# A change to a kernel

A Trainium2 kernel in raw Bass. Each change is traced through the code before it is run; then its result is given, and at the end why.

## The inputs

From the reference program:

~~~python
kernel_name = 'mk_cond_seq_d2_seqx_r4_29a394'
~~~

The reference program's inputs, by name, type and shape:

~~~text
x: float32 [16, 256, 256]
cond_2048: float32 [16, 512]
mask_BxSx1_fk1: float32 [16, 256, 1]
mask_BxS_ik0: int32 [16, 256]
L0_cond_ln_w: float32 [256]
L0_cond_ln_b: float32 [256]
L0_cond_Wq: float32 [256, 256]
L0_cond_bq: float32 [256]
L0_cond_Wk: float32 [256, 256]
L0_cond_bk: float32 [256]
L0_cond_Wv: float32 [256, 256]
L0_cond_bv: float32 [256]
L0_cond_W_emb: float32 [512, 512]
L0_cond_b_emb: float32 [512]
L0_cond_ln2_w: float32 [256]
L0_cond_ln2_b: float32 [256]
L0_cond_W_out: float32 [256, 256]
L0_cond_b_out: float32 [256]
L1_cond_norm_scale: float32 [256]
L1_cond_norm_bias: float32 [256]
L1_cond_Wq: float32 [256, 256]
L1_cond_bq: float32 [256]
L1_cond_Wk: float32 [256, 256]
L1_cond_bk: float32 [256]
L1_cond_Wv: float32 [256, 256]
L1_cond_bv: float32 [256]
L1_cond_film_emb_W: float32 [512, 512]
L1_cond_film_emb_b: float32 [512]
L1_cond_film_norm_scale: float32 [256]
L1_cond_film_norm_bias: float32 [256]
L1_cond_film_out_W: float32 [256, 256]
L1_cond_film_out_b: float32 [256]
~~~

## The kernel

This version passes the check below. Parts that the changes do not touch are left out, as marked.

~~~python
from contextlib import ExitStack
import concourse.bass as bass
from concourse import mybir
P = 128
ACT = mybir.ActivationFunctionType
ALU = mybir.AluOpType
F32 = mybir.dt.float32
F16 = mybir.dt.float16
I32 = mybir.dt.int32
AX_X = mybir.AxisListType.X
EPS = 1e-5
Z_SCALE = 256.0
W_SCALE = 64.0
G_SCALE = 64.0
QKV_SCALE = Z_SCALE * W_SCALE
# ... lines 16 to 20 left out
    def __init__(self, base, front, layer=None):
        self.base, self.front, self.layer = base, front, layer
        self.static = layer is None
# ... lines 24 to 26 left out
        self.index = step.base + k
        self.parity = k % 2
        self.static = step.static
        self.exists = not step.static or 0 <= k < sequences * layers
        self.layer = k // sequences if step.static else step.layer
        self.sequence = self.index - self.layer * sequences
        self.first_two = step.static and k < 2
# ... lines 34 to 36 left out
def two_layers(nc, x, cond_t, mask0_row, mask1_row, mask0_col, mask1_col, identity, indicators,
               columns, rows, w_in, w_emb, w_out, out):
    B, S, D = x.shape
    L = w_in.shape[0]
    TE = w_emb.shape[1]
    T, C, EC = S // P, D // P, TE // P
    DH = (32, 16)
    HEADS = [D // d for d in DH]
    HC = [P // d for d in DH]
    N = T * D
    LAST = B * L
# ... lines 48 to 52 left out
    with ctx:
        def sb(name, shape, dt=F32):
            return ctx.enter_context(nc.sbuf_tensor(name, shape, dt))
        def pair(name, shape, dt=F32):
            return [sb(f"{name}{i}", shape, dt) for i in range(2)]
        def bank(name):
            return ctx.enter_context(nc.psum_tensor(name, [P, 512], F32))
        def sem(name):
            return ctx.enter_context(nc.semaphore(name))
        x_all = sb("x_all", [P, B * N])
# ... lines 63 to 66 left out
        w_raw = [sb(f"w_raw{l}", [P, C * 3 * D]) for l in range(L)]
        wo_raw = [sb(f"wo_raw{l}", [P, C * D]) for l in range(L)]
        bo = 2 * D
        wemb = [sb(f"wemb{l}", [P, EC * 2 * D]) for l in range(L)]
        row_b = [sb(f"row_b{l}", [P, 3 * D]) for l in range(L)]
        w_hi = [sb(f"w_hi{l}", [P, C * 3 * D], F16) for l in range(L)]
        w_lo = [sb(f"w_lo{l}", [P, C * 3 * D], F16) for l in range(L)]
        w_tmp = sb("w_tmp", [P, C * 3 * D])
# ... lines 75 to 84 stand in the diff
        cond_s = sb("cond_s", [P, EC * B])
        cond_t2 = sb("cond_t2", [P, EC * B])
        film = sb("film", [P, 4 * B])
        item_col = [sb(f"item_col{l}", [P, B * 6]) for l in range(L)]
        m0c = sb("m0c", [P, B * T])
        m1c = sb("m1c", [P, B * T], I32)
        m0r = sb("m0r", [B, S])
        m1r = sb("m1r", [B, S], I32)
# ... lines 93 to 106 stand in the diff
        y_rsum, y_n = pair("y_rsum", [P, T * 16]), pair("y_n", [P, N])
        y_stats, y_mv, y_rstd = pair("y_stats", [P, T * 6]), pair("y_mv", [P, T * 2]), pair("y_rstd", [P, T])
        y_nm, y_shift, y_z = pair("y_nm", [P, T]), pair("y_shift", [P, T]), pair("y_z", [P, N])
        icol = pair("icol", [P, 2 * C])
        h, th, g = pair("h", [P, N]), pair("th", [P, N]), pair("g", [P, N])
        g_hi, g_lo = pair("g_hi", [P, N], F16), pair("g_lo", [P, N], F16)
        ps_zk = bank("ps_zk")
        ps_qv = [bank(f"ps_qv{t}") for t in range(T)]
        ps_eo = bank("ps_eo")
        ps_qy = bank("ps_qy")
        ps_att = bank("ps_att")
        ps_y = [bank(f"ps_y{t}") for t in range(T)]
        const_in, cond_in, col_in, mask_in = map(sem, ("const_in", "cond_in", "col_in", "mask_in"))
        w_in_s = [sem(f"w_in{l}") for l in range(L)]
        w_late_in = [sem(f"w_late_in{l}") for l in range(L)]
        x_in = [sem(f"x_in{i}") for i in range(2)]
        m_row_in = [sem(f"m_row_in{i}") for i in range(2)]
        mask_rows_made, mask_rows_out = sem("mask_rows_made"), sem("mask_rows_out")
        ln_b_ready, w_scaled, w_hi_made, w_ready = map(sem, ("ln_b_ready", "w_scaled", "w_hi_made", "w_ready"))
        wo_scaled, wo_hi_made, wo_ready = map(sem, ("wo_scaled", "wo_hi_made", "wo_ready"))
        rows_done, rows_made, rows_scaled, rows_split = map(sem, ("rows_done", "rows_made", "rows_scaled", "rows_split"))
        rows_ready, ck_done, ck_made, ck_ready = map(sem, ("rows_ready", "ck_done", "ck_made", "ck_ready"))
        film_done, film_made, film_mixed, item_col_ready = map(
            sem, ("film_done", "film_made", "film_mixed", "item_col_ready"))
# ... lines 131 to 138 stand in the diff
        q_max_ready, q_sub_ready, v_ready, eq_ready = map(sem, ("q_max_ready", "q_sub_ready", "v_ready", "eq_ready"))
        turned_done, ek_row_ready, eq_t_ready = map(sem, ("turned_done", "ek_row_ready", "eq_t_ready"))
        k_rsum_ready, att_done, att_s_ready, att_t_done, att_t_ready = map(
# ... lines 142 to 149 stand in the diff
        block = ctx.enter_context(nc.Block())
        def wait_apart(engine, item, *waits):
            if not item.static:
                for _, value in waits:
                    engine.compute_val(value)
                engine.wait_ge(waits[0][0], 1)
            for semaphore, value in waits:
                engine.wait_ge(semaphore, value)
        def steps(engine, run):
            for front in range(0, 6):
                run(Step(0, front))
            with engine.Fori(6, B - 1, 2) as r:
                for u in range(2):
                    run(Step(r, u, 0))
            for front in range(B, B + 6):
                run(Step(0, front))
# ... lines 166 to 172 stand in the diff
        def part(tile, i, width=D):
            return tile[:, i * width:(i + 1) * width]
        @block.sync
        def _(sp):
# ... lines 177 to 180 left out
            sp.dma_start(m1r[:, :], mask1_row).then_inc(mask_in, 16)
            sp.dma_start(row_b[0][:, :], rows[0].partition_broadcast(P)).then_inc(w_in_s[0], 16)
            sp.wait_ge(mask_rows_made, L)
            for l in range(L):
# ... lines 185 to 191 stand in the diff
                        sp.wait_ge(k_add_ready, j - 1)
                    row = mask_dram[m.layer, m.sequence] if m.static else mask_dram[m.layer, bass.ds(m.sequence, 1), :].rearrange("a n -> (a n)")
                    sp.dma_start(m_row[p][:, :], row.partition_broadcast(P)).then_inc(m_row_in[p], 16)
                if s.static and s.front == 2:
                    with sp.Fori(2, B - 1, 2) as b:
                        for u in range(2):
                            sp.wait_ge(x_in[u], 8 * b)
                            sp.dma_start(x_all[:, bass.ds((b + u) * N, N)].rearrange("p (a t f) -> p a t f", a=1, t=T),
                                         x_dram[:, bass.ds(b + u, 1)]).then_inc(x_in[u], 16)
                if done.exists and done.layer == 1:
                    sp.wait_ge(x_new, done.index + 1)
# ... lines 203 to 208 left out
        def _(act):
            act.dma_start(x_all[:, 0:N].rearrange("p (t f) -> p t f", t=T), x_dram[:, 0]).then_inc(x_in[0], 16)
            act.dma_start(ident[:, :], identity).then_inc(const_in, 16)
            act.dma_start(head_ind[:, :], indicators).then_inc(const_in, 16)
            act.dma_start(x_all[:, N:2 * N].rearrange("p (t f) -> p t f", t=T), x_dram[:, 1]).then_inc(x_in[1], 16)
# ... lines 214 to 216 left out
            for l in range(L):
                if l:
                    act.dma_start(w_raw[l][:, :].rearrange("p (c n) -> p c n", c=C),
                                  w_in[l].rearrange("(c p) n -> p c n", p=P)).then_inc(w_in_s[l], 16)
                    act.dma_start(row_b[l][:, :], rows[l].partition_broadcast(P)).then_inc(w_in_s[l], 16)
# ... lines 222 to 226 left out
            nc.scalar.activation(cond_t2[:, :], cond[:, :], ACT.Tanh, scale=0.5).then_inc(cond_tanh, 1)
            def z_high(a):
                j, p = a.index, a.parity
                act.wait_ge(zt_done, j + 1)
                if not a.first_two:
                    act.wait_ge(qv_done[T - 1], j - 1)
                nc.scalar.activation(z_hi[p][:, :], ps_zk[:, :], ACT.Copy, scale=Z_SCALE).then_inc(z_hi_ready, 1)
            def exps_turned(a):
                j, p = a.index, a.parity
                act.wait_ge(turned_done, j + 1)
                if not a.first_two:
                    act.wait_ge(y_done, j - 1)
                nc.scalar.activation(ek_row[p][:, :], ps_eo[:, :], ACT.Copy).then_inc(ek_row_ready, 1)
                nc.scalar.activation(eq_t[p][:, :], ps_qy[:, :], ACT.Copy).then_inc(eq_t_ready, 1)
            def exp_k(a):
                j, p = a.index, a.parity
                act.wait_ge(k_neg_ready, j + 1)
                if not a.first_two:
                    act.wait_ge(turned_done, j - 1)
                    act.wait_ge(k_rsum_ready, j - 1)
                for c in range(C):
                    last = nc.scalar.activation(part(ek[p], c), part(k_neg[p], c), ACT.Exp, scale=-1.0,
                                                bias=k_neg_max[p][:, c:c + 1], accum_out=k_sum[p][:, c:c + 1])
                last.then_inc(ek_ready, 1)
            def exp_q(a):
                j, p = a.index, a.parity
                act.wait_ge(q_sub_ready, T * j + T)
                if not a.first_two:
                    act.wait_ge(turned_done, j - 1)
                nc.scalar.activation(eq[p][:, :], q_sub[p][:, :], ACT.Exp, scale=1.0 / QKV_SCALE).then_inc(eq_ready, 1)
            def condition(a):
                j, p = a.index, a.parity
                act.wait_ge(yzt_done, j + 1)
# ... lines 260 to 262 left out
                for c in range(C):
                    last = nc.scalar.activation(part(h[p], c), part(ps_qy, c), ACT.Identity,
                                                scale=icol[p][:, 2 * c:2 * c + 1], bias=icol[p][:, 2 * c + 1:2 * c + 2])
                last.then_inc(h_ready, 1)
                act.wait_ge(h_ready, j + 1)
                nc.scalar.activation(th[p][:, :], h[p][:, :], ACT.Tanh, scale=0.5).then_inc(th_ready, 1)
            def g_high(a):
                j, p = a.index, a.parity
                act.wait_ge(g_ready, j + 1)
                if not a.first_two:
                    act.wait_ge(o_done, j - 1)
                nc.scalar.activation(g_hi[p][:, :], g[p][:, :], ACT.Copy, scale=G_SCALE).then_inc(g_hi_ready, 1)
            def att_turned(a):
                j, p = a.index, a.parity
                act.wait_ge(att_t_done, j - B + 1)
# ... lines 278 to 298 stand in the diff
            pool.wait_ge(neg_half_made, 1)
            def indicators_in_place():
                pool.wait_ge(const_in, 32)
                first = 0
                for l in range(L):
                    for p in range(2):
                        for c in range(C):
                            base = c * (P + HC[l]) + P
# ... lines 307 to 318 stand in the diff
                    pool.wait_ge(ck_ready, a.layer + 1)
                free = [] if a.first_two else [(k_neg_ready, j - 1)]
                wait_apart(pool, a, (m_row_in[p], 8 * (j - p) + 16), *free)
                for c in range(C):
                    last = pool.tensor_scalar(part(k_add[p], c), m_row[p][:, :], ck[a.layer][:, c:c + 1], 1.0,
                                              ALU.add, ALU.mult)
                last.then_inc(k_add_ready, 1)
            def v_columns(a):
# ... lines 327 to 329 left out
                if not a.first_two:
                    pool.wait_ge(v_ready, T * (j - 1))
                first = a.sequence * 6 + 2 * C
                pool.tensor_copy(vcol[p][:, :], item_col[a.layer][:, bass.ds(first, T)]).then_inc(vcol_ready, 1)
            def ab_columns(a):
                j, p = a.index, a.parity
                if a.starts_layer:
                    pool.wait_ge(item_col_ready, a.layer + 1)
                if not a.first_two:
                    pool.wait_ge(h_ready, j - 1)
                pool.tensor_copy(icol[p][:, :], item_col[a.layer][:, bass.ds(a.sequence * 6, 2 * C)])\
# ... lines 341 to 359 stand in the diff
                    k_addend(m)
# ... lines 361 to 369 stand in the diff
            vec = nc.vector
            def constants():
                vec.memset(neg_half[:, :], -0.5).then_inc(neg_half_made, 1)
                vec.memset(sel_q[:, :], 0.0)
                vec.memset(sel_o[:, :], 0.0).then_inc(sel_cleared, 1)
                dve.wait_ge(sel_cleared, 1)
                for r in (0, 32):
                    vec.memset(sel_q[r:r + 1, :], Z_SCALE)
# ... lines 378 to 407 left out
            def layer_weights(l):
# ... lines 409 to 411 left out
                W = 3 * D
# ... lines 413 to 419 left out
                vec.tensor_tensor(w_lo[l][:, :], w_tmp[:, :], w_hi[l][:, :], ALU.subtract).then_inc(w_ready, 1)
            def out_weights(l):
                dve.wait_ge(w_late_in[l], 32)
                dve.wait_ge(w_ready, l + 1)
                vec.tensor_scalar(w_tmp[:, 0:C * D], wo_raw[l][:, :], W_SCALE, None, ALU.mult).then_inc(wo_scaled, 1)
# ... lines 425 to 427 left out
                vec.tensor_tensor(wo_lo[l][:, :], w_tmp[:, 0:C * D], wo_hi[l][:, :], ALU.subtract).then_inc(wo_ready, 1)
            def k_bias(l, bank):
                dve.wait_ge(ck_done, l + 1)
                vec.tensor_tensor(ck[l][:, :], bank[:, 0:C], col[:, 18 * l + 4:18 * l + 6], ALU.add).then_inc(ck_made, 1)
                dve.wait_ge(ck_made, l + 1)
                vec.tensor_scalar(ck[l][:, :], ck[l][:, :], QKV_SCALE, None, ALU.mult).then_inc(ck_ready, 1)
            def row_biases(l, bank):
# ... lines 435 to 451 stand in the diff
                vec.scalar_tensor_tensor(cond_s[:, :], cond_t2[:, :], 1.0, cond[:, :], ALU.add, ALU.mult)\
                   .then_inc(cond_silu, 1)
            def film_columns(l, bank, first):
                base = 18 * l
                dve.wait_ge(film_done, l + 1)
                if l:
                    dve.wait_ge(item_col_ready, l)
                for e in range(2 * C):
                    last = vec.tensor_scalar(film[:, e * B:(e + 1) * B], bank[:, first + e * B:first + (e + 1) * B], 0.5,
                                             col[:, base + 6 + e:base + 7 + e], ALU.mult, ALU.add)
                last.then_inc(film_made, 1)
                dve.wait_ge(film_made, l + 1)
                it = item_col[l][:, :].rearrange("p (b k) -> p k b", k=6)
                for c in range(C):
                    l2w, l2b = col[:, base + 10 + c:base + 11 + c], col[:, base + 12 + c:base + 13 + c]
                    vec.tensor_scalar(it[:, 2 * c, :], film[:, c * B:(c + 1) * B], 1.0, l2w, ALU.add, ALU.mult)
                    last = vec.tensor_scalar(it[:, 2 * c + 1, :], film[:, c * B:(c + 1) * B], 1.0, l2b, ALU.add, ALU.mult)
                last.then_inc(film_mixed, 1)
                dve.wait_ge(film_mixed, l + 1)
                for c in range(C):
# ... lines 472 to 478 stand in the diff
                else:
                    dve.wait_ge(x_new, j - B + 1)
# ... lines 481 to 502 stand in the diff
                vec.scalar_tensor_tensor(z_lo[p][:, :], ps_zk[:, :], Z_SCALE, z_hi[p][:, :], ALU.mult, ALU.subtract)\
                   .then_inc(z_lo_ready, 1)
            def k_shift(a):
                j, p = a.index, a.parity
                free = [] if a.first_two else [(ek_ready, j - 1)]
                wait_apart(dve, a, (k_done, j + 1), (k_add_ready, j + 1), *free)
                for c in range(C):
                    last = vec.tensor_tensor_reduce(out=part(k_neg[p], c), in0=part(ps_zk, c), in1=part(k_add[p], c),
# ... lines 511 to 538 stand in the diff
                    dve.wait_ge(y_done, j - 1)
                for c in range(C):
                    base = c * (P + HC[l])
                    dst = att_e[l][p][:, base:base + P] if l == 0 else part(att_s[p], c, P)
# ... lines 543 to 563 stand in the diff
                j, p = a.index, a.parity
                dve.wait_ge(y_n_ready, j + 1)
# ... lines 566 to 578 stand in the diff
                vec.scalar_tensor_tensor(g[p][:, :], th[p][:, :], 1.0, h[p][:, :], ALU.add, ALU.mult).then_inc(g_ready, 1)
            def g_low(a):
                j, p = a.index, a.parity
                dve.wait_ge(g_hi_ready, j + 1)
                vec.scalar_tensor_tensor(g_lo[p][:, :], g[p][:, :], G_SCALE, g_hi[p][:, :], ALU.mult, ALU.subtract)\
                   .then_inc(g_lo_ready, 1)
            def residual(a):
                j = a.index
                dve.wait_ge(o_done, j + 1)
                xs = x_all[:, bass.ds(a.sequence * N, N)]
                vec.scalar_tensor_tensor(xs, ps_eo[:, :], 1.0 / OUT_SCALE, xs, ALU.mult, ALU.add).then_inc(x_new, 1)
            constants()
            ln_bias(0)
# ... lines 592 to 638 stand in the diff
            mm, turn = nc.tensor.matmul, nc.tensor.transpose
            W = 3 * D
            def row_bias_products(l, bank):
# ... lines 642 to 648 stand in the diff
                last.then_inc(rows_done, 1)
# ... lines 650 to 656 stand in the diff
                                  ln_b[l][:, c * P:c * P + 1], start=(c == 0), stop=(c == C - 1))
                last.then_inc(ck_done, 1)
            def film_products(l, bank, first):
                pe.wait_ge(w_late_in[l], 32)
# ... lines 661 to 668 left out
            def turn_z(a):
                j, p = a.index, a.parity
                pe.wait_ge(z_ready, j + 1)
                if not (a.static and a.index == 0):
                    pe.wait_ge(k_neg_ready, j)
                for c in range(C):
                    for t in range(T):
                        last = turn(ps_zk[:, c * S + t * P:c * S + (t + 1) * P],
                                    z[p][:, t * D + c * P:t * D + (c + 1) * P], ident[:, :])
                last.then_inc(zt_done, 1)
            def project_k(a):
# ... lines 680 to 683 left out
                for d in range(C):
                    n = 0
                    for c in range(C):
                        for w, zz in ((w_hi, z_hi), (w_hi, z_lo), (w_lo, z_hi)):
                            last = mm(part(ps_zk, d), w[l][:, c * W + d * P:c * W + (d + 1) * P], part(zz[p], c),
# ... lines 689 to 709 stand in the diff
                pe.wait_ge(ek_ready, j + 1)
                if not a.first_two:
                    pe.wait_ge(x_new, j - 1)
                for t in range(T):
                    for c in range(C):
                        turn(ps_eo[:, t * D + c * P:t * D + (c + 1) * P],
                             ek[p][:, c * S + t * P:c * S + (t + 1) * P], ident[:, :])
                pe.wait_ge(eq_ready, j + 1)
# ... lines 718 to 723 left out
                last.then_inc(turned_done, 1)
            def attend(a):
                j, p, l = a.index, a.parity, a.layer
                pe.wait_ge(ek_row_ready, j + 1)
# ... lines 728 to 736 stand in the diff
                        pe.wait_ge(att_t_ready, j - B)
                    else:
                        pe.wait_ge(att_s_ready, j)
                for c in range(C):
                    for t in range(T):
                        last = mm(part(ps_att, c, P), ek_row[p][:, t * D + c * P:t * D + (c + 1) * P],
                                  v[p][:, t * D + c * P:t * D + (c + 1) * P], start=(t == 0), stop=(t == T - 1))
                last.then_inc(att_done, 1)
            def turn_att(a):
                j, p = a.index, a.parity
                pe.wait_ge(att_s_ready, j + 1)
                for c in range(C):
                    last = turn(part(ps_att, C + c, P), part(att_s[p], c, P), ident[:, :])
                last.then_inc(att_t_done, 1)
            def attention_out(a):
                j, p, l = a.index, a.parity, a.layer
                E = P + HC[l]
                pe.wait_ge(eq_t_ready, j + 1)
                if l == 0:
                    pe.wait_ge(att_s_ready, j + 1)
                else:
                    pe.wait_ge(att_t_ready, j - B + 1)
                if a.static and a.index == 0:
                    pe.wait_ge(ind_made, 1)
                    pe.wait_ge(film_made, 1)
                else:
                    pe.wait_ge(y_n_ready, j)
                for t in range(T):
                    for c in range(C):
                        last = mm(part(ps_y[t], c, E), eq_t[p][:, c * S + t * P:c * S + (t + 1) * P],
                                  part(att_e[l][p], c, E), start=True, stop=True)
                last.then_inc(y_done, 1)
            def turn_y(a):
                j, p = a.index, a.parity
                pe.wait_ge(y_z_ready, j + 1)
# ... lines 772 to 777 left out
                last.then_inc(yzt_done, 1)
            def project_out(a):
                j, p, l = a.index, a.parity, a.layer
                pe.wait_ge(g_lo_ready, j + 1)
                if a.starts_layer:
                    pe.wait_ge(wo_ready, l + 1)
                if a.next_exists:
                    pe.wait_ge(ek_row_ready, j + 2)
                for t in range(T):
                    n = 0
                    for c in range(C):
                        for gg, w in ((g_hi, wo_hi), (g_hi, wo_lo), (g_lo, wo_hi)):
# ... lines 790 to 796 stand in the diff
            pe.wait_ge(const_in, 32)
            def step(s):
                tz, pr, aa, o = (at(s, back) for back in range(1, 5))
                if pr.exists:
                    project_k(pr)
                if aa.exists:
                    turn_exps(aa)
                if pr.exists:
                    project_qv(pr, 0)
                if o.exists:
# ... lines 807 to 827 stand in the diff
def kernel(**inputs):
    import numpy as np
    import concourse.bacc as bacc
    from concourse.bass_utils import run_bass_kernel_spmd as run
    f = {n: np.asarray(a) for n, a in inputs.items()}
    P, B, S = 128, f["x"].shape[0], f["x"].shape[1]
    names = [dict(lw="L0_cond_ln_w", lb="L0_cond_ln_b", q="L0_cond_Wq", bq="L0_cond_bq", k="L0_cond_Wk", bk="L0_cond_bk",
                  v="L0_cond_Wv", bv="L0_cond_bv", e="L0_cond_W_emb", be="L0_cond_b_emb", l2w="L0_cond_ln2_w",
                  l2b="L0_cond_ln2_b", o="L0_cond_W_out", bo="L0_cond_b_out"),
             dict(lw="L1_cond_norm_scale", lb="L1_cond_norm_bias", q="L1_cond_Wq", bq="L1_cond_bq", k="L1_cond_Wk",
                  bk="L1_cond_bk", v="L1_cond_Wv", bv="L1_cond_bv", e="L1_cond_film_emb_W", be="L1_cond_film_emb_b",
                  l2w="L1_cond_film_norm_scale", l2b="L1_cond_film_norm_bias", o="L1_cond_film_out_W",
                  bo="L1_cond_film_out_b")]
# ... lines 841 to 868 left out
~~~

## The check

Each version is built for the chip and then run in the instruction-level simulator with its race detector on. The run must end, and the outputs must be finite and agree with the reference within bounds. A version can fail by a data race, a semaphore race, a deadlock, NaN or inf, wrong values, a read of memory that it has not written, or a refusal by the build. The simulator fills memory that was never written with NaN and refuses most reads of bytes that still belong to an earlier tile.

## Change 1, to the kernel above

~~~diff
--- before.py
+++ after.py
@@ -75,10 +75,9 @@
         wo_hi = [sb(f"wo_hi{l}", [P, C * D], F16) for l in range(L)]
         wo_lo = [sb(f"wo_lo{l}", [P, C * D], F16) for l in range(L)]
         ln_b = [sb(f"ln_b{l}", [P, C * P]) for l in range(L)]
-        cv = [sb(f"cv{l}", [P, D]) for l in range(L)]
         ck = [sb(f"ck{l}", [P, C]) for l in range(L)]
-        bias_hi_lo = [sb(f"bias_hi_lo{l}", [64, 2 * D], F16) for l in range(L)]
-        bias_tmp = sb("bias_tmp", [64, 4 * D])
+        bias_hi_lo = [sb(f"bias_hi_lo{l}", [64, 3 * D], F16) for l in range(L)]
+        bias_row, bias_tmp = sb("bias_row", [64, 3 * D]), sb("bias_tmp", [64, 3 * D])
         sel_q = sb("sel_q", [64, P], F16)
         sel_o = sb("sel_o", [64, P], F16)
         cond = sb("cond", [P, EC * B])
@@ -93,14 +92,13 @@
         m_add = [sb(f"m_add{l}", [B, S]) for l in range(L)]
         neg_half = sb("neg_half", [P, T])
         x_stats, x_mv, x_rstd = pair("x_stats", [P, T * 6]), pair("x_mv", [P, T * 2]), pair("x_rstd", [P, T])
-        x_ve, y_ve = pair("x_ve", [P, T]), pair("y_ve", [P, T])
+        x_ve, y_ve, x_nm, x_shift = (pair(n, [P, T]) for n in ("x_ve", "y_ve", "x_nm", "x_shift"))
         z, z_hi, z_lo = pair("z", [P, N]), pair("z_hi", [P, N], F16), pair("z_lo", [P, N], F16)
         m_row, k_add = pair("m_row", [P, S]), pair("k_add", [P, C * S])
         k_neg, k_neg_max, k_sum = pair("k_neg", [P, C * S]), pair("k_neg_max", [P, C]), pair("k_sum", [P, C])
         ek, ek_row = pair("ek", [P, C * S]), pair("ek_row", [P, N])
         q_max, q_sub, eq = pair("q_max", [P, T * 16]), pair("q_sub", [P, N]), pair("eq", [P, N])
         eq_t, v = pair("eq_t", [P, C * S]), pair("v", [P, N])
-        v_sum = pair("v_sum", [P, T])
         vcol = pair("vcol", [P, T])
         k_rsum, att_s = pair("k_rsum", [P, C]), pair("att_s", [P, C * P])
         att_e = [pair(f"att_e{l}_", [P, C * (P + HC[l])]) for l in range(L)]
@@ -131,8 +129,8 @@
         cond_tanh, cond_silu, vmask_made = map(sem, ("cond_tanh", "cond_silu", "vmask_made"))
         neg_half_made, sel_cleared, sel_made, ind_made, block_mask_made = map(
             sem, ("neg_half_made", "sel_cleared", "sel_made", "ind_made", "block_mask_made"))
-        x_bn, x_stats_ready, x_ve_ready, x_rstd_ready, z_ready = map(
-            sem, ("x_bn", "x_stats_ready", "x_ve_ready", "x_rstd_ready", "z_ready"))
+        x_bn, x_stats_ready, x_powered, x_shift_ready, z_ready = map(
+            sem, ("x_bn", "x_stats_ready", "x_powered", "x_shift_ready", "z_ready"))
         zt_done, z_hi_ready, z_lo_ready = map(sem, ("zt_done", "z_hi_ready", "z_lo_ready"))
         k_done, k_add_ready, k_neg_ready, ek_ready = map(sem, ("k_done", "k_add_ready", "k_neg_ready", "ek_ready"))
         qv_done = [sem(f"qv{t}_done") for t in range(T)]
@@ -142,8 +140,8 @@
             sem, ("k_rsum_ready", "att_done", "att_s_ready", "att_t_done", "att_t_ready"))
         y_done, y_rsum_ready, y_n_ready, y_bn, y_stats_ready = map(
             sem, ("y_done", "y_rsum_ready", "y_n_ready", "y_bn", "y_stats_ready"))
-        y_ve_ready, y_rstd_ready, y_shift_ready, y_z_ready, yzt_done = map(
-            sem, ("y_ve_ready", "y_rstd_ready", "y_shift_ready", "y_z_ready", "yzt_done"))
+        y_powered, y_shift_ready, y_z_ready, yzt_done = map(
+            sem, ("y_powered", "y_shift_ready", "y_z_ready", "yzt_done"))
         vcol_ready, icol_ready, h_ready, th_ready, g_ready, g_hi_ready, g_lo_ready = map(
             sem, ("vcol_ready", "icol_ready", "h_ready", "th_ready", "g_ready", "g_hi_ready", "g_lo_ready"))
         o_done, x_new, out_out = map(sem, ("o_done", "x_new", "out_out"))
@@ -166,7 +164,7 @@
             with engine.Fori(B + 6, LAST - 1, 2) as r:
                 for u in range(2):
                     run(Step(r, u, 1))
-            for front in range(LAST, LAST + 6):
+            for front in range(LAST, LAST + 4):
                 run(Step(0, front))
         def at(step, back):
             return Item(step, back, B, L)
@@ -185,7 +183,7 @@
                 sp.dma_start(mask_dram[l], m_add[l][:, :]).then_inc(mask_rows_out, 16)
             sp.wait_ge(mask_rows_out, 16 * L)
             def step(s):
-                m, done = at(s, 1), at(s, 5)
+                m, done = at(s, 1), at(s, 4)
                 if m.exists:
                     j, p = m.index, m.parity
                     if not m.first_two:
@@ -278,21 +276,45 @@
                 dst = att_e[1][p][:, :].rearrange("p (c n) -> p c n", c=C)[:, :, 0:P]
                 nc.scalar.activation(dst, ps_att[:, C * P:2 * C * P].rearrange("p (c n) -> p c n", c=C), ACT.Copy)\
                   .then_inc(att_t_ready, 1)
+            def normalise(a):
+                j, p = a.index, a.parity
+                act.wait_ge(x_shift_ready, j + 1)
+                if not a.first_two:
+                    act.wait_ge(zt_done, j - 1)
+                for t in range(T):
+                    last = nc.scalar.activation(part(z[p], t), x_all[:, bass.ds(a.sequence * N + t * D, D)], ACT.Identity,
+                                                scale=x_rstd[p][:, t:t + 1], bias=x_shift[p][:, t:t + 1])
+                last.then_inc(z_ready, 1)
+            def v_masked(a, t):
+                j, p = a.index, a.parity
+                act.wait_ge(q_sub_ready, T * j + t + 1)
+                if t == 0:
+                    act.wait_ge(vcol_ready, j + 1)
+                    if not a.first_two:
+                        act.wait_ge(att_done, j - 1)
+                nc.scalar.activation(part(v[p], t), ps_qv[t][:, D:2 * D], ACT.Copy, scale=vcol[p][:, t:t + 1])\
+                  .then_inc(v_ready, 1)
             def step(s):
                 tz, pr, aa, o = at(s, 1), at(s, 2), at(s, 3), at(s, 4)
+                if tz.exists:
+                    normalise(tz)
                 if aa.exists:
                     exps_turned(aa)
                 if pr.exists:
                     exp_k(pr)
                 if o.exists:
                     condition(o)
-                    g_high(o)
+                if pr.exists:
+                    v_masked(pr, 0)
                 if aa.exists and aa.layer == 1:
                     att_turned(aa)
+                if o.exists:
+                    g_high(o)
                 if tz.exists:
                     z_high(tz)
                 if pr.exists:
                     exp_q(pr)
+                    v_masked(pr, 1)
             steps(act, step)
         @block.gpsimd
         def _(pool):
@@ -307,12 +329,19 @@
                             last = pool.tensor_copy(att_e[l][p][:, base:base + HC[l]], head_ind[:, first:first + HC[l]])
                     first += HC[l]
                 last.then_inc(ind_made, 1)
+            def scale_and_shift(a, mv, ve, nm, rstd, shift, powered, done):
+                j, p = a.index, a.parity
+                pool.tensor_scalar(ve[p][:, :], mv[p][:, 1:2 * T:2], EPS, 1.0, ALU.add, ALU.mult)
+                pool.tensor_scalar(nm[p][:, :], mv[p][:, 0:2 * T:2], -1.0, 0.0, ALU.mult, ALU.add).then_inc(powered, 1)
+                pool.wait_ge(powered, 2 * j + 1)
+                pool.tensor_tensor(rstd[p][:, :], ve[p][:, :], neg_half[:, :], ALU.pow).then_inc(powered, 1)
+                pool.wait_ge(powered, 2 * j + 2)
+                pool.tensor_tensor(shift[p][:, :], nm[p][:, :], rstd[p][:, :], ALU.mult).then_inc(done, 1)
             def x_scale(a):
                 j, p = a.index, a.parity
-                pool.wait_ge(x_ve_ready, j + 1)
-                if not a.first_two:
-                    pool.wait_ge(z_ready, j - 1)
-                pool.tensor_tensor(x_rstd[p][:, :], x_ve[p][:, :], neg_half[:, :], ALU.pow).then_inc(x_rstd_ready, 1)
+                free = [] if a.first_two else [(z_ready, j - 1)]
+                wait_apart(pool, a, (x_stats_ready, j + 1), *free)
+                scale_and_shift(a, x_mv, x_ve, x_nm, x_rstd, x_shift, x_powered, x_shift_ready)
             def k_addend(a):
                 j, p = a.index, a.parity
                 if a.starts_layer:
@@ -341,19 +370,19 @@
                     .then_inc(icol_ready, 1)
             def y_normalise(a):
                 j, p = a.index, a.parity
-                pool.wait_ge(y_ve_ready, j + 1)
-                if not a.first_two:
-                    pool.wait_ge(yzt_done, j - 1)
-                pool.tensor_tensor(y_rstd[p][:, :], y_ve[p][:, :], neg_half[:, :], ALU.pow).then_inc(y_rstd_ready, 1)
-                pool.wait_ge(y_rstd_ready, j + 1)
-                pool.tensor_tensor(y_shift[p][:, :], y_nm[p][:, :], y_rstd[p][:, :], ALU.mult).then_inc(y_shift_ready, 1)
+                free = [] if a.first_two else [(yzt_done, j - 1)]
+                wait_apart(pool, a, (y_stats_ready, j + 1), *free)
+                scale_and_shift(a, y_mv, y_ve, y_nm, y_rstd, y_shift, y_powered, y_shift_ready)
                 wait_apart(pool, a, (y_shift_ready, j + 1))
                 for t in range(T):
                     last = pool.tensor_scalar(part(y_z[p], t), part(y_n[p], t), y_rstd[p][:, t:t + 1],
                                               y_shift[p][:, t:t + 1], ALU.mult, ALU.add)
                 last.then_inc(y_z_ready, 1)
             def step(s):
-                f, m, nm = at(s, 0), at(s, 1), at(s, 3)
+                f, m, o = at(s, 0), at(s, 1), at(s, 4)
+                if o.exists:
+                    y_normalise(o)
+                    ab_columns(o)
                 if f.exists:
                     x_scale(f)
                 if m.exists:
@@ -361,9 +390,6 @@
                     v_columns(m)
                 if s.static and s.front == 1:
                     indicators_in_place()
-                if nm.exists:
-                    ab_columns(nm)
-                    y_normalise(nm)
             steps(pool, step)
         @block.vector
         def _(dve):
@@ -435,17 +461,14 @@
                 dve.wait_ge(rows_done, l + 1)
                 if l:
                     dve.wait_ge(rows_ready, l)
-                vec.tensor_tensor(cv[l][:, :], bank[:, D:2 * D], row_b[l][:, D:2 * D], ALU.add)
-                vec.tensor_tensor(bias_tmp[:, 0:D], bank[0:64, 0:D], row_b[l][0:64, 0:D], ALU.add).then_inc(rows_made, 1)
+                vec.tensor_tensor(bias_row[:, 0:2 * D], bank[0:64, :], row_b[l][0:64, 0:2 * D], ALU.add)
+                vec.tensor_copy(bias_row[:, 2 * D:3 * D], row_b[l][0:64, bo:bo + D]).then_inc(rows_made, 1)
                 dve.wait_ge(rows_made, l + 1)
-                vec.tensor_scalar(cv[l][:, :], cv[l][:, :], QKV_SCALE, None, ALU.mult)
-                vec.tensor_scalar(bias_tmp[:, D:2 * D], bias_tmp[:, 0:D], W_SCALE, None, ALU.mult)
-                vec.tensor_scalar(bias_tmp[:, 2 * D:3 * D], row_b[l][0:64, bo:bo + D], W_SCALE, None, ALU.mult)\
-                   .then_inc(rows_scaled, 1)
+                vec.tensor_scalar(bias_tmp[:, :], bias_row[:, :], W_SCALE, None, ALU.mult).then_inc(rows_scaled, 1)
                 dve.wait_ge(rows_scaled, l + 1)
-                vec.tensor_copy(bias_hi_lo[l][:, :], bias_tmp[:, D:3 * D]).then_inc(rows_split, 1)
+                vec.tensor_copy(bias_hi_lo[l][:, :], bias_tmp[:, :]).then_inc(rows_split, 1)
                 dve.wait_ge(rows_split, l + 1)
-                vec.tensor_tensor(bias_hi_lo[l][32:64, :], bias_tmp[32:64, D:3 * D], bias_hi_lo[l][32:64, :],
+                vec.tensor_tensor(bias_hi_lo[l][32:64, :], bias_tmp[32:64, :], bias_hi_lo[l][32:64, :],
                                   ALU.subtract).then_inc(rows_ready, 1)
             def silu_cond():
                 dve.wait_ge(cond_tanh, 1)
@@ -472,7 +495,7 @@
                     last = vec.tensor_tensor(it[:, 2 * c + 1, :], it[:, 2 * c + 1, :],
                                              film[:, (C + c) * B:(C + c + 1) * B], ALU.add)
                 last.then_inc(item_col_ready, 1)
-            def stats(a):
+            def x_statistics(a):
                 j, p = a.index, a.parity
                 if a.layer == 0:
                     dve.wait_ge(x_in[p], 8 * (j - p) + 16)
@@ -481,22 +504,13 @@
                 for t in range(T):
                     last = vec.bn_stats(x_stats[p][:, 6 * t:6 * t + 6], x_all[:, bass.ds(a.sequence * N + t * D, D)])
                 last.then_inc(x_bn, 1)
-                wait_apart(dve, a, (x_bn, j + 1))
+            def x_aggregate(a):
+                j, p = a.index, a.parity
+                free = [] if a.first_two else [(x_shift_ready, j - 1)]
+                wait_apart(dve, a, (x_bn, j + 1), *free)
                 for t in range(T):
                     last = vec.bn_aggr(x_mv[p][:, 2 * t:2 * t + 2], x_stats[p][:, 6 * t:6 * t + 6])
                 last.then_inc(x_stats_ready, 1)
-                dve.wait_ge(x_stats_ready, j + 1)
-                vec.tensor_scalar(x_ve[p][:, :], x_mv[p][:, 1:2 * T:2], EPS, None, ALU.add).then_inc(x_ve_ready, 1)
-            def normalise(a):
-                j, p = a.index, a.parity
-                dve.wait_ge(x_rstd_ready, j + 1)
-                if not a.first_two:
-                    dve.wait_ge(zt_done, j - 1)
-                for t in range(T):
-                    last = vec.tensor_scalar(part(z[p], t), x_all[:, bass.ds(a.sequence * N + t * D, D)],
-                                             x_mv[p][:, 2 * t:2 * t + 1], x_rstd[p][:, t:t + 1],
-                                             ALU.subtract, ALU.mult)
-                last.then_inc(z_ready, 1)
             def z_low(a):
                 j, p = a.index, a.parity
                 dve.wait_ge(z_hi_ready, j + 1)
@@ -511,28 +525,27 @@
                                                     scale=-1.0 / QKV_SCALE, scalar=BIG, op0=ALU.add, op1=ALU.min,
                                                     accum_out=k_neg_max[p][:, c:c + 1])
                 last.then_inc(k_neg_ready, 1)
-            def q_shift_and_v(a, t):
+            def q_maximum(a, t):
                 j, p, l = a.index, a.parity, a.layer
                 dve.wait_ge(qv_done[t], j + 1)
-                if t == 0:
-                    dve.wait_ge(vcol_ready, j + 1)
-                    if not a.first_two:
-                        dve.wait_ge(eq_ready, j - 1)
-                        dve.wait_ge(att_done, j - 1)
+                q = ps_qv[t][:, 0:D].rearrange("p (h d) -> p h d", d=DH[l])
+                vec.tensor_reduce(q_max[p][:, t * 16:t * 16 + HEADS[l]], q, AX_X, ALU.max).then_inc(q_max_ready, 1)
+            def q_shift(a, t):
+                j, p, l = a.index, a.parity, a.layer
+                dve.wait_ge(q_max_ready, T * j + t + 1)
+                if t == 0 and not a.first_two:
+                    dve.wait_ge(eq_ready, j - 1)
                 q = ps_qv[t][:, 0:D].rearrange("p (h d) -> p h d", d=DH[l])
                 q_m = q_max[p][:, t * 16:t * 16 + HEADS[l]]
-                vec.tensor_reduce(q_m, q, AX_X, ALU.max).then_inc(q_max_ready, 1)
-                vec.tensor_tensor_reduce(out=part(v[p], t), in0=ps_qv[t][:, D:2 * D], in1=cv[l][:, :],
-                                         scale=vcol[p][:, t:t + 1], scalar=0.0, op0=ALU.add, op1=ALU.add,
-                                         accum_out=v_sum[p][:, t:t + 1]).then_inc(v_ready, 1)
-                dve.wait_ge(q_max_ready, T * j + t + 1)
                 vec.tensor_tensor(part(q_sub[p], t).rearrange("p (h d) -> p h d", d=DH[l]), q,
                                   q_m.unsqueeze(2).to_broadcast([P, HEADS[l], DH[l]]), ALU.subtract)\
                    .then_inc(q_sub_ready, 1)
+            def k_sums(a):
+                j, p = a.index, a.parity
+                dve.wait_ge(ek_ready, j + 1)
+                vec.reciprocal(k_rsum[p][:, :], k_sum[p][:, :]).then_inc(k_rsum_ready, 1)
             def att_scale(a):
                 j, p, l = a.index, a.parity, a.layer
-                dve.wait_ge(ek_ready, j + 1)
-                vec.reciprocal(k_rsum[p][:, :], k_sum[p][:, :]).then_inc(k_rsum_ready, 1)
                 dve.wait_ge(k_rsum_ready, j + 1)
                 dve.wait_ge(att_done, j + 1)
                 if not a.first_two:
@@ -543,21 +556,27 @@
                     last = vec.scalar_tensor_tensor(dst, part(ps_att, c, P), k_rsum[p][:, c:c + 1],
                                                     block_mask[l][:, :], ALU.mult, ALU.mult)
                 last.then_inc(att_s_ready, 1)
+            def y_views(a):
+                W = P + HC[a.layer]
+                y = [ps_y[t][:, 0:C * W].rearrange("p (c n) -> p c n", c=C) for t in range(T)]
+                r = [y_rsum[a.parity][:, t * 16:t * 16 + HEADS[a.layer]].rearrange("p (c n) -> p c n", c=C)
+                     for t in range(T)]
+                return [v[:, :, 0:P] for v in y], [v[:, :, P:W] for v in y], r
+            def y_sums(a):
+                dve.wait_ge(y_done, a.index + 1)
+                _, sums, r = y_views(a)
+                for t in range(T):
+                    last = vec.reciprocal(r[t], sums[t])
+                last.then_inc(y_rsum_ready, 1)
             def y_divide(a):
                 j, p, l = a.index, a.parity, a.layer
-                W = P + HC[l]
-                dve.wait_ge(y_done, j + 1)
-                r = [y_rsum[p][:, t * 16:t * 16 + HEADS[l]].rearrange("p (c n) -> p c n", c=C) for t in range(T)]
-                y = [ps_y[t][:, 0:C * W].rearrange("p (c n) -> p c n", c=C) for t in range(T)]
-                for t in range(T):
-                    last = vec.reciprocal(r[t], y[t][:, :, P:W])
-                last.then_inc(y_rsum_ready, 1)
+                y, _, r = y_views(a)
                 dve.wait_ge(y_rsum_ready, j + 1)
                 if not a.first_two:
                     dve.wait_ge(y_z_ready, j - 1)
                 for t in range(T):
                     last = vec.tensor_tensor(part(y_n[p], t).rearrange("p (c h d) -> p c h d", c=C, d=DH[l]),
-                                             y[t][:, :, 0:P].rearrange("p c (h d) -> p c h d", d=DH[l]),
+                                             y[t].rearrange("p c (h d) -> p c h d", d=DH[l]),
                                              r[t].unsqueeze(3).to_broadcast([P, C, HC[l], DH[l]]), ALU.mult)
                 last.then_inc(y_n_ready, 1)
             def y_statistics(a):
@@ -566,13 +585,12 @@
                 for t in range(T):
                     last = vec.bn_stats(y_stats[p][:, 6 * t:6 * t + 6], part(y_n[p], t))
                 last.then_inc(y_bn, 1)
+            def y_aggregate(a):
+                j, p = a.index, a.parity
                 wait_apart(dve, a, (y_bn, j + 1))
                 for t in range(T):
                     last = vec.bn_aggr(y_mv[p][:, 2 * t:2 * t + 2], y_stats[p][:, 6 * t:6 * t + 6])
                 last.then_inc(y_stats_ready, 1)
-                dve.wait_ge(y_stats_ready, j + 1)
-                vec.tensor_scalar(y_nm[p][:, :], y_mv[p][:, 0:2 * T:2], -1.0, None, ALU.mult)
-                vec.tensor_scalar(y_ve[p][:, :], y_mv[p][:, 1:2 * T:2], EPS, None, ALU.add).then_inc(y_ve_ready, 1)
             def gate(a):
                 j, p = a.index, a.parity
                 dve.wait_ge(th_ready, j + 1)
@@ -592,47 +610,57 @@
             mask_rows()
             layer_weights(0)
             def step(s):
-                f, tz, pr, aa, o, done = (at(s, back) for back in range(6))
-                if done.exists:
-                    residual(done)
+                f, tz, pr, aa, o = (at(s, back) for back in range(5))
                 if pr.exists:
                     k_shift(pr)
                 if f.exists:
-                    stats(f)
+                    x_statistics(f)
+                if aa.exists:
+                    k_sums(aa)
+                if f.exists:
+                    x_aggregate(f)
                 if s.static and s.front == 0:
                     k_bias(0, ps_y[0])
                     row_biases(0, ps_att)
                     block_masks()
                     value_masks()
                 if pr.exists:
-                    q_shift_and_v(pr, 0)
+                    q_maximum(pr, 0)
+                    q_shift(pr, 0)
                 if aa.exists:
                     att_scale(aa)
                 if o.exists:
                     gate(o)
+                if pr.exists:
+                    q_maximum(pr, 1)
+                if o.exists:
                     g_low(o)
-                if pr.exists:
-                    q_shift_and_v(pr, 1)
-                if f.exists:
-                    normalise(f)
+                if aa.exists:
+                    y_sums(aa)
+                if pr.exists:
+                    q_shift(pr, 1)
+                if aa.exists:
+                    y_divide(aa)
                 if tz.exists:
                     z_low(tz)
                 if aa.exists:
-                    y_divide(aa)
                     y_statistics(aa)
+                if o.exists:
+                    residual(o)
+                if aa.exists:
+                    y_aggregate(aa)
                 if s.static and s.front == 2:
                     silu_cond()
                     out_weights(0)
                     film_columns(0, ps_y[0], 0)
-                if s.static and s.front == 3:
                     layer_weights(1)
                     ln_bias(1)
+                if s.static and s.front == 3:
+                    row_biases(1, ps_att)
                 if s.static and s.front == 4:
-                    row_biases(1, ps_att)
-                if s.static and s.front == 5:
                     k_bias(1, ps_att)
+                    film_columns(1, ps_att, 64)
                     out_weights(1)
-                    film_columns(1, ps_att, 64)
             steps(dve, step)
         @block.tensor
         def _(pe):
@@ -642,7 +670,7 @@
                 pe.wait_ge(w_in_s[l], 32)
                 pe.wait_ge(ln_b_ready, l + 1)
                 if l:
-                    pe.wait_ge(att_s_ready, 2)
+                    pe.wait_ge(att_s_ready, 1)
                 for c in range(C):
                     last = mm(bank[:, :], ln_b[l][:, c * P:(c + 1) * P], w_raw[l][:, c * W + D:(c + 1) * W],
                               start=(c == 0), stop=(c == C - 1))
@@ -650,7 +678,7 @@
             def k_bias_products(l, bank):
                 if l:
                     pe.wait_ge(rows_ready, l + 1)
-                    pe.wait_ge(att_s_ready, 3)
+                    pe.wait_ge(att_s_ready, 2)
                 for d in range(C):
                     for c in range(C):
                         last = mm(bank[:, d:d + 1], w_raw[l][:, c * W + d * P:c * W + (d + 1) * P],
@@ -689,21 +717,23 @@
                                       start=(n == 0), stop=(n == 3 * C - 1))
                             n += 1
                 last.then_inc(k_done, 1)
-            def project_qv(a, t):
+            def project_qv(a, t, between=None):
                 j, p, l = a.index, a.parity, a.layer
                 if a.starts_layer and t == 0:
                     pe.wait_ge(rows_ready, l + 1)
                     pe.wait_ge(sel_made, 1)
                 if not (a.static and a.index == 0):
-                    pe.wait_ge(q_sub_ready, T * (j - 1) + t + 1)
+                    pe.wait_ge(v_ready, T * (j - 1) + t + 1)
                 n = 0
                 for c in range(C):
                     for zz, w in ((z_hi, w_hi), (z_hi, w_lo), (z_lo, w_hi)):
                         last = mm(ps_qv[t][:, :], zz[p][:, c * S + t * P:c * S + (t + 1) * P], w[l][:, c * W + D:(c + 1) * W],
                            start=(n == 0), stop=(n == 3 * C - 1))
                         if n == 0:
-                            mm(ps_qv[t][:, 0:D], sel_q[:, :], bias_hi_lo[l][:, 0:D], start=False, stop=False)
+                            mm(ps_qv[t][:, :], sel_q[:, :], bias_hi_lo[l][:, 0:2 * D], start=False, stop=False)
                         n += 1
+                    if c == 0 and between:
+                        between()
                 last.then_inc(qv_done[t], 1)
             def turn_exps(a):
                 j, p = a.index, a.parity
@@ -728,9 +758,9 @@
                 pe.wait_ge(v_ready, T * j + T)
                 if a.static and a.index == 0:
                     pe.wait_ge(rows_ready, 1)
+                elif a.static and a.index == 1:
+                    pe.wait_ge(rows_ready, 2)
                 elif a.static and a.index == 2:
-                    pe.wait_ge(rows_ready, 2)
-                elif a.static and a.index == 3:
                     pe.wait_ge(item_col_ready, 2)
                 if not (a.static and a.index == 0):
                     if a.after_layer1:
@@ -790,7 +820,7 @@
                             mm(part(ps_eo, t), gg[p][:, c * S + t * P:c * S + (t + 1) * P], part(w[l], c),
                                start=(n == 0), stop=False)
                             n += 1
-                    last = mm(part(ps_eo, t), sel_o[:, :], bias_hi_lo[l][:, D:2 * D], start=False, stop=True)
+                    last = mm(part(ps_eo, t), sel_o[:, :], bias_hi_lo[l][:, 2 * D:3 * D], start=False, stop=True)
                 last.then_inc(o_done, 1)
             row_bias_products(0, ps_att)
             k_bias_products(0, ps_y[0])
@@ -807,21 +837,22 @@
                     turn_y(o)
                 if aa.exists:
                     attend(aa)
-                if pr.exists:
-                    project_qv(pr, 1)
-                if aa.exists and aa.layer == 1:
+                turns = aa.exists and aa.layer == 1
+                if pr.exists:
+                    project_qv(pr, 1, (lambda: turn_att(aa)) if turns else None)
+                elif turns:
                     turn_att(aa)
+                if aa.exists:
+                    attention_out(aa)
                 if tz.exists:
                     turn_z(tz)
+                if o.exists:
+                    project_out(o)
                 if s.static and s.front == 2:
                     film_products(0, ps_y[0], 0)
-                if aa.exists:
-                    attention_out(aa)
-                if o.exists:
-                    project_out(o)
+                if s.static and s.front == 3:
+                    row_bias_products(1, ps_att)
                 if s.static and s.front == 4:
-                    row_bias_products(1, ps_att)
-                if s.static and s.front == 5:
                     k_bias_products(1, ps_att)
                     film_products(1, ps_att, 64)
             steps(pe, step)
~~~

### Trace

1. The diff, in order.
- Buffers: `cv`, `v_sum` removed; `bias_hi_lo` becomes [64, 3D]; `bias_row` added, `bias_tmp` becomes [64, 3D]; `x_nm`, `x_shift` pairs added.
- Semaphores: `x_ve_ready`, `x_rstd_ready`, `y_ve_ready`, `y_rstd_ready` removed; `x_powered`, `x_shift_ready`, `y_powered` added.
- Tail: `range(LAST, LAST + 4)`; SP's `done` at back 4.
- ACT: gains `normalise` and `v_masked`; `g_high` moves after `att_turned`.
- Pool: `scale_and_shift`; `y_normalise` and `ab_columns` at back 4, first in the step.
- DVE: row biases rewritten; statistics, q and y work split; `residual` at back 4; layer-1 preparation one step or so earlier.
- PE: `project_qv` waits on `v_ready` and takes `between`; 512-wide bias matmul; `turn_z` and the layer-1 products move; `attend` constants shift.

2. Tail. The deepest item is now back 4. The last item LAST-1 is `o` at front LAST+3, which is the last value of `range(LAST, LAST + 4)`. SP's `done` at back 4 is the item whose `residual(o)` runs in the same DVE step, and it waits `x_new >= done.index + 1`. The first loop at front 6 has `o` = 2 and the second at B+6 has `o` = B+2, so layers and the `first_two` exemption stay right. SP issues `m`'s row before that wait, so the wait only delays the next step's mask row.

3. Row biases. D=256 follows from C=2 and the 512-wide bank. `bank` holds q in 0:256 and v in 256:512, since the weights are columns D to 3D. `bias_row[:, 0:2 * D]` adds bank and `row_b`; the copy adds the output bias at 2D:3D. Both precede `rows_made`, and DVE's FIFO puts the add before the copy that increments. The new operands are one PSUM input and SBUF elsewhere, on 64 partitions: legal. The hi half fills rows 0-63, then rows 32-63 become the low half, and `sel_q` picks rows 0 and 32 at `Z_SCALE`. So ps_qv gets 64·256·bias = `QKV_SCALE`·bias in the v columns, which the old `cv` added. `v_masked` multiplies by `vcol`: the same value. The bias matmul comes after the `start` one in the same bank, so it accumulates. For l=1 the `rows_ready` wait frees `bias_row` and `bias_tmp`. `project_out` reads 2D:3D, where the output bias now lies.

4. x normalisation, item j. `bn_aggr` fills `x_mv`, then `x_stats_ready` = j+1. Pool makes `ve`, then `nm` with `powered` 2j+1, waits that, makes `rstd` with 2j+2, waits that, makes `shift`. Item 0: waits 1, 2; item 1: 3, 4; item 6: 13, 14. Only Pool increments it, in order. Is `ve` covered by `nm`'s increment? Each Q7 core takes its own 16 partitions in order, and completion needs all eight cores, so yes. The result x·rstd − mean·rstd is the old formula.

5. Reuse in that chain. `x_mv[p]`: `x_aggregate` waits `x_shift_ready >= j - 1`, so Pool's item j-2 has finished reading. `x_rstd`, `x_shift`: Pool waits `z_ready >= j - 1`, the ACT read of j-2. `z[p]`: ACT waits `zt_done >= j - 1`. x_all reaches ACT through DVE's x_in or x_new wait, then x_stats_ready and x_shift_ready; the same item's residual comes only after PE work that follows z_ready. All closed.

6. y chain. `y_mv[p]` is rewritten by `y_aggregate(j)` with no wait of its own on Pool. Can Pool still be reading j-2's? `y_divide(j)` on DVE earlier waited `y_z_ready >= j - 1`, and Pool's item j-2 raised that after reading `mv`. Closed. Pool's read of `y_n` follows `y_stats_ready`, later on DVE than `y_n_ready`. The `yzt_done` wait covers y_z.

7. ps_qv. Readers are now DVE (`q_maximum`, `q_shift`) and ACT (`v_masked`); by the Trainium skill's PSUM page two engines on one bank and quadrant collide, reads included. ACT waits `q_sub_ready >= T * j + t + 1`, the last DVE read of bank t. PE's next write waits `v_ready >= T * (j - 1) + t + 1`; ACT raises v_ready in order (item 0: 1, 2; item 1: 3, 4). So neither pair meets. `v[p]` is guarded by `att_done >= j - 1`, `vcol` by the Pool wait `v_ready, T * (j - 1)`, `q_sub` by `eq_ready`. `q_max` is touched by DVE alone, and its read waits `q_max_ready`. A Copy with a [P, 1] scale reads PSUM and writes SBUF: pointer scales are an ACT feature.

8. Step order, middle step s. PE: project_k(pr), turn_exps(aa), qv0, turn_y(o), attend(aa), qv1 with turn_att, attention_out, turn_z, project_out.
- `turn_att` inside qv1 waits `att_s_ready`; DVE reaches `att_scale` after k_shift, x_statistics, k_sums, x_aggregate and q_shift(0), which need, beside DVE's own counts, only project_k, ek_ready, earlier Pool work, qv0, `x_in` and an earlier `eq_ready`. No need of qv1.
- DVE `gate(o)` needs ACT `condition(o)`, which needs turn_y and Pool's columns; ACT runs it before v_masked(0).
- DVE `g_low` needs `g_high`, after `att_turned`, after turn_att, which PE issues without waiting on g.
- DVE `y_sums` needs attention_out: eq_t_ready from early ACT, att_t_ready from `att_turned`, y_n_ready of the prior item.
- ACT `z_high` needs turn_z, whose waits are z_ready (first on ACT) and k_neg_ready (first on DVE).
- `exp_q` needs q_shift(1), which lies after y_sums; neither needs exp_q.
- residual needs project_out: g_lo_ready and ek_row_ready, both earlier. Pool's first work needs the previous step's y_aggregate; x_scale needs this step's early x_aggregate.
No cycle in the printed lines.

9. ps_eo. turn_exps(j) waits `x_new >= j - 1`, meaning residual of j-2, now in the step before. project_out(j-1) comes later in the step behind `ek_row_ready >= j + 1`. No reader is overwritten.

10. ps_att in the prologue. Step 3: attend(0), att_scale(0), then row_bias_products(1) behind `att_s_ready, 1`; DVE's row_biases(1) at its end. attend(1) in step 4 waits `rows_ready, 2`. k_bias_products(1) waits `att_s_ready, 2` and rows_ready 2; attend(2) in step 5 waits `item_col_ready, 2`, raised after k_bias(1) and film_columns(1). PE's need of `ln_b_ready` 2 is met at DVE's step 2. film_products(1) writes ps_att while k_bias(1) may read it; the waits in lines 661 to 668 are left out, and the pair was adjacent before too, so nothing printed decides it. In layer 1, turn_att writes the upper half after att_scale's read, and attend of the next item waits `att_t_ready, j - B`.

11. ps_y[0] and weights. film_products(0) stays in step 2, where aa and o do not exist, so the moved calls change nothing; attention_out(0) waits `film_made, 1`. w_tmp users keep the order layer_weights(0), out_weights(0), layer_weights(1), out_weights(1). Lines 409 to 419 are left out in part. out_weights(1) ends step 4, and project_out(B) comes much later behind `wo_ready`.

12. Space: bias_hi_lo +1 KiB, bias_row +3, bias_tmp −1, cv −2: about +1 KiB a partition, the small tiles nearly cancelling. The total cannot be formed.

13. Weighing. No fault was found. The riskiest new access is ACT's read of ps_qv beside DVE's, closed by `act.wait_ge(q_sub_ready, T * j + t + 1)` and PE's `v_ready` wait. The remaining doubt is in the lines left out around film_products, layer_weights and condition. The forecast is a pass.

Verdict before the run: it passes the check (chance of passing: 82 in 100).

### Result

The version passed the check.

## Why change 1 passed

A near version failed with a data race:

~~~text
PsumBankConflict: PSUM bank conflict (core 0): Activation READ(ps_qv0) and the earlier DVE READ(ps_qv0) both use PSUM bank 1, partitions 0-31, and nothing orders them: the earlier instruction is DVE instruction #46 and engine Activation is only synchronized with DVE instructions through #41.
Prior Instruction I-1601 : DVE TensorReduce wait:S[qv0_done]>=1 out=[dt.float32@q_max0_set:[[32, 128], [1, 8]]] in=[dt.float32@ps_qv0_set:[[512, 128], [32, 8], [1, 32]]] op=AluOpType.max axis=AxisListType.X  update:S[q_max_ready]++1
[cut]
~~~

From that version to this one:

~~~diff
--- before.py
+++ after.py
@@ -288,5 +288,5 @@
             def v_masked(a, t):
                 j, p = a.index, a.parity
-                act.wait_ge(qv_done[t], j + 1)
+                act.wait_ge(q_sub_ready, T * j + t + 1)
                 if t == 0:
                     act.wait_ge(vcol_ready, j + 1)
@@ -311,10 +311,9 @@
                 if o.exists:
                     g_high(o)
-                if pr.exists:
-                    v_masked(pr, 1)
                 if tz.exists:
                     z_high(tz)
                 if pr.exists:
                     exp_q(pr)
+                    v_masked(pr, 1)
             steps(act, step)
         @block.gpsimd
@@ -725,5 +724,4 @@
                     pe.wait_ge(sel_made, 1)
                 if not (a.static and a.index == 0):
-                    pe.wait_ge(q_sub_ready, T * (j - 1) + t + 1)
                     pe.wait_ge(v_ready, T * (j - 1) + t + 1)
                 n = 0
@@ -845,6 +843,4 @@
                 elif turns:
                     turn_att(aa)
-                if s.static and s.front == 2:
-                    film_products(0, ps_y[0], 0)
                 if aa.exists:
                     attention_out(aa)
@@ -853,4 +849,6 @@
                 if o.exists:
                     project_out(o)
+                if s.static and s.front == 2:
+                    film_products(0, ps_y[0], 0)
                 if s.static and s.front == 3:
                     row_bias_products(1, ps_att)
~~~

The easiest place to break was `ps_qv[t]`. The change gives these banks a second reading engine: `q_maximum` and `q_shift` on DVE, `v_masked` on ACT. The rule is on the Trainium skill's PSUM page and in the message: two engines may not use one bank and quadrant at once, reads included.

`act.wait_ge(q_sub_ready, T * j + t + 1)` keeps them apart. DVE raises that count on its last read of bank t, after waiting for `qv_done[t]` and `q_max_ready`, so the wait also covers PE's write.

The near version had `act.wait_ge(qv_done[t], j + 1)` there. The message names DVE #46, a TensorReduce waiting `qv0_done` >= 1: `q_maximum`. An Activation read of `ps_qv0` was synchronised with DVE only through #41. The printed part names no Activation instruction; `v_masked` is likely, since its wait is the changed line and no other printed ACT line reads `ps_qv`. PE's increment released both readers and ordered neither.

The same wait allows PE's shorter guard. `v_ready` at `T * (j - 1) + t + 1` now implies that DVE has finished with bank t, so the separate `q_sub_ready` wait could go. Dropping it under the near version's ACT wait is not run.

On a chip. No chip run of this version is shown, and a pass in the simulator leaves that open.

The trace in hindsight. The forecast was right. Step 7 decided it: it names both readers, the reads-included rule, and the two waits that close the bank. Recounted: `powered` 13 and 14 for item 6, o = 2 at front 6, and 1 + 3 - 1 - 2 = +1 KiB in step 12. Step 10 left `film_products(1)` against `k_bias(1)` on `ps_att` open, and step 11 left `layer_weights` partly unseen. Both rested on left-out lines; the pass settles them for the checker only.

To carry over. When a change moves one of two reads of a PSUM bank to another engine, check that the second reader waits on the first reader's last read, not only on the PE write, and that the next PE write waits for the later of the two.
